# A change to a kernel

A Trainium2 kernel in raw Bass. Each change is traced through the code before it is run; then its result is given, and at the end why.

## The inputs

From the reference program:

~~~python
kernel_name = 'mk_seq_preln_d1_jaxref_r8_22c363'
_drawn_inputs = setup_inputs
def setup_inputs(seed: int=0):
    np.random.seed(seed)
    _w = jnp.asarray
    def _L0_attn_setup():
        import jax, jax.numpy as jnp
        import numpy as np
        DIM = 128
        HEADS = 16
        DIM_HEAD = 64
        SOFTCLAMP = 50.0
        def _rmsnorm(x, w):
            eps = jnp.finfo(x.dtype).eps
            var = jnp.mean(jnp.square(x), axis=-1, keepdims=True)
            return x * jax.lax.rsqrt(var + eps) * w
        def _head_rmsnorm(x, gamma):
            norm = jnp.linalg.norm(x, axis=-1, keepdims=True)
            normed = x / jnp.maximum(norm, 1e-12)
            scale = (gamma + 1.0) * DIM_HEAD ** 0.5
            return normed * scale[None, :, None, :]
        key = jax.random.key(seed)
        ks = jax.random.split(key, 7)
        b, n = (4, 256)
        di = HEADS * DIM_HEAD
        s = 0.02
        return {'tokens': jax.random.normal(ks[0], (b, n, DIM), dtype=jnp.float32), 'norm_w': jnp.ones((DIM,), dtype=jnp.float32), 'Wq': jax.random.normal(ks[1], (DIM, di), dtype=jnp.float32) * s, 'Wkv': jax.random.normal(ks[2], (DIM, 2 * di), dtype=jnp.float32) * s, 'Wo': jax.random.normal(ks[3], (di, DIM), dtype=jnp.float32) * s, 'q_gamma': jnp.zeros((HEADS, DIM_HEAD), dtype=jnp.float32), 'k_gamma': jnp.zeros((HEADS, DIM_HEAD), dtype=jnp.float32)}
    _L0_attn_in = _L0_attn_setup()
    def _L0_ffn_setup():
        import jax, jax.numpy as jnp
        import numpy as np
        def _binarize(w):
            alpha = jax.lax.stop_gradient(jnp.mean(jnp.abs(w), axis=1, keepdims=True))
            bw = alpha * jnp.sign(w)
            return w + jax.lax.stop_gradient(bw - w)
        key = jax.random.key(seed)
        k1, k2, k3, k4, k5 = jax.random.split(key, 5)
        D, H = (128, 512)
        x = jax.random.normal(k1, (64, 196, D), dtype=jnp.float32)
        w1 = jax.random.normal(k2, (H, D), dtype=jnp.float32) * 0.02
        b1 = jax.random.normal(k3, (H,), dtype=jnp.float32) * 0.02
        w2 = jax.random.normal(k4, (D, H), dtype=jnp.float32) * 0.02
        b2 = jax.random.normal(k5, (D,), dtype=jnp.float32) * 0.02
        return {'x': x, 'w1': w1, 'b1': b1, 'w2': w2, 'b2': b2}
    _L0_ffn_in = _L0_ffn_setup()
    _d = {'L0_attn_tokens': _L0_attn_in['tokens'], 'L0_attn_norm_w': _L0_attn_in['norm_w'], 'L0_attn_Wq': _L0_attn_in['Wq'], 'L0_attn_Wkv': _L0_attn_in['Wkv'], 'L0_attn_Wo': _L0_attn_in['Wo'], 'L0_attn_q_gamma': _L0_attn_in['q_gamma'], 'L0_attn_k_gamma': _L0_attn_in['k_gamma'], 'L0_ffn_w1': _L0_ffn_in['w1'], 'L0_ffn_b1': _L0_ffn_in['b1'], 'L0_ffn_w2': _L0_ffn_in['w2'], 'L0_ffn_b2': _L0_ffn_in['b2']}
    _x0 = _d['L0_attn_tokens']
    _d['L0_attn_tokens'] = jax.random.normal(jax.random.fold_in(jax.random.key(seed), 1), (32, 256, 128), dtype=_x0.dtype)
    del _x0
    return _d
def setup_inputs(seed=0):
    import zlib
    import numpy as np
    out = dict(_drawn_inputs(seed))
    spreads = {'L0_attn_norm_w': (1.0, 0.6), 'L0_attn_q_gamma': (0.0, 0.8), 'L0_attn_k_gamma': (0.0, 0.8)}
    factors = {'L0_attn_Wq': 3.321,
     'L0_attn_Wkv': 2.939,
     'L0_attn_Wo': 2.93,
     'L0_ffn_b1': 8.0,
     'L0_ffn_b2': 2.775}
    for name, (base, spread) in spreads.items():
        noise = np.random.default_rng([zlib.crc32(name.encode()), seed]).standard_normal(out[name].shape)
        drawn = base * np.exp(spread * noise) if base else spread * noise
        out[name] = jnp.asarray(drawn.astype(out[name].dtype))
    for name, factor in factors.items():
        out[name] = (out[name] * factor).astype(out[name].dtype)
    return out
~~~

## The kernel

This version passes the check below. Parts that the changes do not touch are left out, as marked.

~~~python
import concourse.bass as bass
from concourse import mybir
from contextlib import ExitStack
BATCH, SEQ, DIM = 32, 256, 128
HEADS, DH = 16, 64
HIDDEN = 512
P = 128
TOK = 2 * SEQ
GROUPS = BATCH * SEQ // TOK
NTT = TOK // P
PAIRS = HEADS // 2
INNER = HEADS * DH
QKT = 2 * PAIRS
HT = HIDDEN // P
VECS = 2 * PAIRS + HT + 2
MOM, STEPS = 4, 8
KT = SEQ // P
WSCALE = 64.0
SOFTCLAMP = 50.0
LN_EPS = 1e-5
RMS_EPS = 1.1920928955078125e-07
NORM_FLOOR = 1e-12
RSQRT_MAGIC = 0x5F3759DF
NEWTON_STEPS = 10
PREP, FIN, NORM = "prep", "fin", "norm"
def _jobs(group, kind, *indices):
    return [(group, kind, i) for i in indices]
def _norm(group, j):
    return [(group, "nq", j), (group, "nk", j)]
SLOTS = [
# ... lines 31 to 44 left out
     _jobs(PREP, "v", 6), _jobs(PREP, "v", 7)],
    [_norm(PREP, 0), [], [], _jobs(FIN, "y", 0), _jobs(FIN, "ty", 0)],
]
NEWTON_AT = [(5, 4), (6, 0), (6, 2)]
NORM_PARTS_AT = (6, 3)
SS_ORDER = (0, 1, 3, 2)
BY_SCALAR = ("qk", "v")
FIRST = (_jobs(PREP, "x", 0)
         + [job for n, i in enumerate(SS_ORDER) for job in _jobs(PREP, "qk", *range(4 * i, 4 * i + 4))
            + _jobs(PREP, "v", 2 * n, 2 * n + 1) + _jobs(PREP, "ss", i)]
         + _norm(PREP, 0))
LAST = (_jobs(FIN, "ob", *range(8)) + _jobs(FIN, "wo", 0) + _jobs(FIN, "ta", 0) + _jobs(FIN, "t2", 0)
        + _jobs(FIN, "h", *range(HT)) + _jobs(FIN, "y", 0) + _jobs(FIN, "ty", 0))
def slot_jobs(slot, prep, fin):
    keep = {NORM: True, PREP: prep, FIN: fin}
    return [[job for job in part if keep[job[0]]] for part in SLOTS[slot]]
def iteration_jobs(prep, fin):
    return [job[1:] for s in range(PAIRS) for part in slot_jobs(s, prep, fin) for job in part]
FULL = iteration_jobs(True, True)
# ... lines 64 to 67 left out
    def __init__(self, at, later=0):
        self.at = at
# ... lines 70 to 72 left out
def first_job(kind, i):
    return Job(FIRST.index((PREP, kind, i)))
def job_of(g, kind, i, prep=True, fin=True):
    at = iteration_jobs(prep, fin).index((kind, i))
# ... lines 77 to 79 left out
START_LAST = START1 + (GROUPS - 2) * len(FULL) + len(iteration_jobs(False, True))
# ... lines 81 to 86 left out
def build(nc, x, wq, wkv, wo, w1, w2, vectors, sel32, sel16, out):
    f32, f16, bf16, i32 = mybir.dt.float32, mybir.dt.float16, mybir.dt.bfloat16, mybir.dt.int32
    ALU = mybir.AluOpType
    ACT = mybir.ActivationFunctionType
    AX = mybir.AxisListType
    x_g = x.rearrange("(g s) (t p) d -> g p s t d", s=2, p=P)
    out_g = out.rearrange("(g s) (t p) d -> g p s t d", s=2, p=P)
    with ExitStack() as ctx:
        def sb(name, shape, dt=f32):
            return ctx.enter_context(nc.sbuf_tensor(name, shape, dt))
        def sem(name):
            return ctx.enter_context(nc.semaphore(name))
        consts = sb("consts", [P, P + 4 * 32 + PAIRS * 32 + 2])
        ident = consts[:, 0:P]
        sum_sel = consts[:, P:P + 128].rearrange("p (i m) -> p i m", i=4)
        den_sel = consts[:, 2 * P:2 * P + PAIRS * 32].rearrange("p (j m) -> p j m", j=PAIRS)
        neg_mask = consts[:, 2 * P + PAIRS * 32:2 * P + PAIRS * 32 + 2]
        spread = sb("spread", [P, 2, QKT, P], bf16)
        w_hi = sb("w_hi", [P, 3 * INNER], f16)
        w_lo = sb("w_lo", [P, 3 * INNER], f16)
        wo_sb = sb("wo_sb", [P, PAIRS, DIM])
        sgn1T = sb("sgn1T", [P, HIDDEN], f16)
        sgn2T = sb("sgn2T", [P, HT, P])
        small = sb("small", [P, VECS + HT + 1])
        gq, gk = small[:, 0:PAIRS], small[:, PAIRS:2 * PAIRS]
        b1_sb = small[:, 2 * PAIRS:2 * PAIRS + HT]
        b2_sb, nw = small[:, VECS - 2:VECS - 1], small[:, VECS - 1:VECS]
        alpha1, alpha2 = small[:, VECS:VECS + HT], small[:, VECS + HT:VECS + HT + 1]
        minus_half = sb("minus_half", [P, TOK])
        quarter = sb("quarter", [P, 2, NTT])
        x_in = [sb(f"x_in{b}", [P, NTT, DIM]) for b in range(2)]
        stat1 = sb("stat1", [P, NTT, 6])
# ... lines 119 to 123 left out
        raw = sb("raw", [P, QKT + 4, TOK])
        squares = sb("squares", [P, 4, TOK])
# ... lines 126 to 134 left out
        q_high = [sb(f"q_high{b}", [P, 2, TOK], f16) for b in range(2)]
        q_low = [sb(f"q_low{b}", [P, 2, TOK], f16) for b in range(2)]
        probs = [[sb(f"probs{b}{e}", [P, 2 * KT * SEQ]) for e in range(2)] for b in range(2)]
        o_sb = sb("o_sb", [P, PAIRS + 2, TOK])
        rden = sb("rden", [P, SEQ])
        part_d = sb("part_d", [P, SEQ], bf16)
        rd3 = sb("rd3", [P, SEQ], bf16)
# ... lines 142 to 150 left out
        hid = sb("hid", [P, HT, TOK])
        yT = sb("yT", [P, TOK])
        out_sb = sb("out_sb", [P, NTT, DIM])
        score = ctx.enter_context(nc.psum_tensor("score", [P, 2, 2 * KT * SEQ], f32))
        work = ctx.enter_context(nc.psum_tensor("work", [P, 2, TOK], f32))
        o_ps = ctx.enter_context(nc.psum_tensor("o_ps", [P, TOK], f32))
        den_ps = ctx.enter_context(nc.psum_tensor("den_ps", [P, 2 * SEQ], f32))
        weights_loaded = sem("weights_loaded")
        setup_step = sem("setup_step")
        signs_turned = sem("signs_turned")
        x_loaded = [sem(f"x_loaded{b}") for b in range(2)]
        res_loaded = sem("res_loaded")
        stored = sem("stored")
        work_full = sem("work_full")
# ... lines 165 to 170 left out
        highs_ready = sem("highs_ready")
        lows_ready = sem("lows_ready")
        rnorm_parts = sem("rnorm_parts")
        scores_full = sem("scores_full")
        scores_taken = sem("scores_taken")
        probs_ready = sem("probs_ready")
        pv_done = sem("pv_done")
        o_taken = sem("o_taken")
        rden_parts = sem("rden_parts")
        row_stats2 = sem("row_stats2")
# ... lines 181 to 185 left out
        x_high = sem("x_high")
        x1_high = sem("x1_high")
        block = ctx.enter_context(nc.Block())
        SETUP_STEPS = 17
        def taken(eng, job):
            eng.wait_ge(work_taken[job.bank], job.turn + 1)
        def run(eng, first, iteration, last):
            first()
            iteration(0, 0, True, False)
            with eng.Fori(0, (GROUPS - 2) // 2) as k:
                iteration(k * 2 + 1, 1, True, True)
                iteration(k * 2 + 2, 0, True, True)
            iteration(GROUPS - 1, 1, False, True)
            last()
        @block.sync
        def _(sp):
            flat = raw[:, :, :].rearrange("p t n -> p (t n)")
            sp.dma_start(x_in[0][:, :, :].rearrange("p (s t) d -> p s t d", s=2), x_g[0]).then_inc(x_loaded[0], 16)
            for dst, src in (
                (small[:, 0:VECS], vectors),
                (flat[:, 0:INNER], wq),
                (flat[:, INNER:3 * INNER], wkv),
                (flat[:, 3 * INNER:3 * INNER + HIDDEN].rearrange("p (t d) -> p t d", t=HT),
                 w1.rearrange("(t p) d -> p t d", p=P)),
                (flat[:, 3 * INNER + HIDDEN:3 * INNER + 2 * HIDDEN], w2),
                (consts[:, :], sel32),
                (spread[:, :, :, :].rearrange("p a t m -> p (a t m)"), sel16),
                (wo_sb[:, :, :], wo.rearrange("(j p) d -> p j d", p=P)),
            ):
                sp.dma_start(dst, src).then_inc(weights_loaded, 16)
            def load_x(g, b):
                sp.dma_start(x_in[b][:, :, :].rearrange("p (s t) d -> p s t d", s=2), x_g[g])\
                    .then_inc(x_loaded[b], 16)
            def first():
                load_x(1, 1)
            def store(g):
                sp.dma_start(out_g[g], out_sb[:, :, :].rearrange("p (s t) d -> p s t d", s=2)).then_inc(stored, 16)
            def iteration(g, b, prep, fin):
                if fin:
                    if not (isinstance(g, int) and g == 1):
                        sp.wait_ge(x1_normed, g * NTT - NTT)
                    sp.dma_start(x_res[:, :, :].rearrange("p (s t) d -> p s t d", s=2), x_g[g - 1])\
                        .then_inc(res_loaded, 16)
                if prep and not (isinstance(g, int) and g == GROUPS - 2):
                    sp.wait_ge(x_normed, g * NTT + NTT)
                    load_x(g + 2, b)
                if fin:
                    taken(sp, job_of(g, "ty", 0, prep, fin))
                    store(g - 1)
            first()
            iteration(0, 0, True, False)
            with sp.Fori(0, (GROUPS - 4) // 2) as k:
                iteration(k * 2 + 1, 1, True, True)
                iteration(k * 2 + 2, 0, True, True)
            iteration(GROUPS - 3, 1, True, True)
            iteration(GROUPS - 2, 0, True, True)
            iteration(GROUPS - 1, 1, False, True)
            sp.wait_ge(x1_normed, (GROUPS - 1) * NTT)
            sp.dma_start(x_res[:, :, :].rearrange("p (s t) d -> p s t d", s=2), x_g[GROUPS - 1])\
                .then_inc(res_loaded, 16)
            taken(sp, last_job("ty", 0))
            store(GROUPS - 1)
            sp.wait_ge(stored, 16 * GROUPS)
        @block.gpsimd
        def _(pool):
            pool.memset(minus_half[:, :], -0.5).then_inc(halves_ready, 1)
            pool.memset(quarter[:, 0, :], 0.25 * (1.0 + RMS_EPS)).then_inc(halves_ready, 1)
            pool.memset(quarter[:, 1, :], 0.25).then_inc(halves_ready, 1)
            pool.wait_ge(halves_ready, 3)
            def row_power(n, stat, mom, scaled, eps, row_stats, steps, ready, result):
                mean, diff, dev, var = (mom[:, i, :] for i in range(MOM))
                fourth = quarter[:, 0 if scaled != 1.0 else 1, :]
                tt, ts = nc.gpsimd.tensor_tensor, nc.gpsimd.tensor_scalar
                pool.wait_ge(row_stats, n * NTT + NTT)
                tt(mean, stat[:, :, 1], stat[:, :, 4], ALU.add).then_inc(steps, 1)
                tt(diff, stat[:, :, 1], stat[:, :, 4], ALU.subtract).then_inc(steps, 1)
                tt(dev, stat[:, :, 2], stat[:, :, 5], ALU.add).then_inc(steps, 1)
                pool.wait_ge(steps, n * STEPS + 3)
                tt(diff, diff, diff, ALU.mult).then_inc(steps, 1)
                ts(mean, mean, 0.5, None, ALU.mult).then_inc(steps, 1)
                ts(dev, dev, scaled / DIM, eps, ALU.mult, ALU.add).then_inc(steps, 1)
                pool.wait_ge(steps, n * STEPS + 6)
                tt(diff, diff, fourth, ALU.mult).then_inc(steps, 1)
                pool.wait_ge(steps, n * STEPS + 7)
                tt(var, dev, diff, ALU.add).then_inc(steps, 1)
                pool.wait_ge(steps, n * STEPS + 8)
                tt(result, var, minus_half[:, 0:NTT], ALU.pow).then_inc(ready, 1)
                pool.wait_ge(ready, n + 1)
            def ln1_power(n):
                row_power(n, stat1, mom1, 1.0 + RMS_EPS, RMS_EPS * LN_EPS, row_stats1, moments1, rms1_ready, rms1[:, :])
            def lows(g, j):
                b = j % 2
                pool.wait_ge(highs_ready, (g * PAIRS + j) * 6 + 6)
                for unit, high, low, across in ((k_unit, k_both, k_both, True), (q_unit, q_high, q_low, False)):
                    for e in range(2):
                        own = slice(e * DH, (e + 1) * DH)
                        to = slice((1 - e) * DH, (2 - e) * DH) if across else own
                        nc.gpsimd.tensor_tensor(low[b][to, e, :], unit[own, :], high[b][own, e, :], ALU.subtract)\
                            .then_inc(lows_ready, 1)
                pool.wait_ge(lows_ready, (g * PAIRS + j) * 4 + 4)
            def ln2_power(n):
                row_power(n, stat2, mom2, 1.0, LN_EPS, row_stats2, moments2, rstd2_ready, rstd2[:, :])
            def first():
                ln1_power(0)
                lows(0, 0)
            def iteration(g, b, prep, fin):
                for j in range(PAIRS):
                    if j == 0 and prep:
                        ln1_power(g + 1)
                    if j < PAIRS - 1:
                        lows(g, j + 1)
                    elif prep:
                        lows(g + 1, 0)
                    if j == 4 and fin:
                        ln2_power(g - 1)
            def last():
                ln2_power(GROUPS - 1)
            run(pool, first, iteration, last)
        @block.scalar
        def _(act):
            def take(job, kind, i, parity):
                bank = work[:, job.bank, :]
                act.wait_ge(work_full, job.number + 1)
                if kind == "v":
                    t, c = i // 2, (i % 2) * TOK
                    last_read = nc.scalar.activation(v_sb[parity][:, t, c:c + TOK], bank, ACT.Copy, scale=1.0 / WSCALE)
                else:
                    nc.scalar.activation(raw[:, raw_place(i, parity), :], bank, ACT.Copy)
                    last_read = nc.scalar.activation(squares[:, i % 4, :], bank, ACT.Square)
                last_read.then_inc(work_taken[job.bank], 1)
            def gelu(n, last_h):
                taken(act, last_h)
                nc.scalar.activation(hid[:, :, :], hid[:, :, :], ACT.Gelu).then_inc(gelu_done, 1)
            def take_o(g, j, parity):
                act.wait_ge(pv_done, g * PAIRS + (j + 1))
                nc.scalar.activation(o_sb[:, o_place(j, parity), :], o_ps[:, :], ACT.Copy).then_inc(o_taken, 1)
            def first():
                for n, (_, kind, i) in enumerate(FIRST):
                    if kind in BY_SCALAR:
                        take(Job(n), kind, i, 0)
            def iteration(g, b, prep, fin):
# ... lines 327 to 330 left out
                for j in range(PAIRS):
# ... lines 332 to 340 left out
                    for e in range(2):
                        act.wait_ge(scores_taken, g * (2 * PAIRS) + (2 * j + e + 1))
                        nc.scalar.activation(probs[j % 2][e][:, :], probs[j % 2][e][:, :], ACT.Exp,
                                             scale=SOFTCLAMP * DH ** -0.5).then_inc(probs_ready, 1)
                        takes(phases[3 + e])
                    if j:
# ... lines 347 to 351 left out
            def last():
                take_o(GROUPS - 1, PAIRS - 1, 1)
                gelu(GROUPS - 1, last_job("h", HT - 1))
            run(act, first, iteration, last)
        @block.tensor
        def _(pe):
            pe.wait_ge(setup_step, SETUP_STEPS)
            flat = raw[:, :, :].rearrange("p t n -> p (t n)")
            for t in range(HT):
                nc.tensor.transpose(work[:, 0, t * P:(t + 1) * P],
                                    flat[:, 3 * INNER + t * P:3 * INNER + (t + 1) * P], ident)
            for t in range(HT):
                last_turn = nc.tensor.transpose(work[:, 1, t * P:(t + 1) * P],
                                                flat[:, 3 * INNER + HIDDEN + t * P:3 * INNER + HIDDEN + (t + 1) * P],
                                                ident)
            last_turn.then_inc(signs_turned, 1)
            pe.wait_ge(setup_step, SETUP_STEPS + 2)
            def job(this, find, kind, i, group, parity):
                bank = work[:, this.bank, :]
                if not (isinstance(this.turn, int) and this.turn == 0):
                    pe.wait_ge(work_taken[this.bank], this.turn)
                def needs(*earlier):
                    others = [of for of in earlier if of.bank != this.bank]
                    if others:
                        taken(pe, max(others, key=lambda of: of.at))
                if kind == "x":
                    pe.wait_ge(x_normed, group * NTT + NTT)
                    for t in range(NTT):
                        mm = nc.tensor.transpose(bank[:, t * P:(t + 1) * P], xn[:, t, :], ident)
                elif kind == "qk":
# ... lines 382 to 432 left out
            def scores(g, j, e):
# ... lines 434 to 437 left out
                for s in range(2):
                    for kt in range(KT):
# ... lines 440 to 443 left out
                        mm = nc.tensor.matmul(score[:, e, c:c + SEQ], keys,
                                              q_low[j % 2][:, e, s * SEQ:(s + 1) * SEQ], start=False, stop=True)
                mm.then_inc(scores_full, 1)
            def values(g, j, parity, s):
                if s == 0:
                    pe.wait_ge(probs_ready, g * (2 * PAIRS) + (2 * j + 2))
                    if not (isinstance(g, int) and g == 0 and j == 0):
                        pe.wait_ge(o_taken, g * PAIRS + j)
                for kt in range(KT):
                    c = (s * KT + kt) * SEQ
# ... lines 454 to 457 left out
            def denominators(g, j):
                if j == 0 and not (isinstance(g, int) and g == 0):
                    pe.wait_ge(rden_parts, g * 6 - 5)
                for kt in range(KT):
                    for s in range(2):
                        c = (s * KT + kt) * SEQ
                        for e in range(2):
                            q = 32 * (2 * e + s)
                            mm = nc.tensor.matmul(den_ps[q:q + 32, 0:SEQ], den_sel[:, j, :],
                                                  probs[j % 2][e][:, c:c + SEQ], start=(j == 0 and kt == 0),
                                                  stop=(j == PAIRS - 1 and kt == KT - 1))
                mm.then_inc(pv_done, 1)
            def first():
                for n, (_, kind, i) in enumerate(FIRST):
                    job(Job(n), first_job, kind, i, 0, 0)
            def iteration(g, b, prep, fin):
                def find(kind, i):
                    return job_of(g, kind, i, prep, fin)
                def jobs(part):
                    for kind_of, kind, i in part:
                        group = {NORM: g, PREP: g + 1, FIN: g - 1}[kind_of]
                        job(find(kind, i), find, kind, i, group, b if kind_of == NORM else 1 - b)
                for j in range(PAIRS):
                    phases = slot_jobs(j, prep, fin)
                    unit = (g, j - 1, b) if j else (g - 1, PAIRS - 1, 1 - b)
                    has_unit = j > 0 or not (isinstance(g, int) and g == 0)
                    jobs(phases[0])
                    for e in range(2):
                        scores(g, j, e)
                        jobs(phases[1 + e])
                    for s in range(2):
                        if has_unit:
                            values(*unit, s)
                        jobs(phases[3 + s])
                    if has_unit:
                        denominators(unit[0], unit[1])
            def last():
                for s in range(2):
                    values(GROUPS - 1, PAIRS - 1, 1, s)
                denominators(GROUPS - 1, PAIRS - 1)
                for _, kind, i in LAST:
                    job(last_job(kind, i), last_job, kind, i, GROUPS - 1, 1)
            run(pe, first, iteration, last)
        @block.vector
        def _(dve):
            flat = raw[:, :, :].rearrange("p t n -> p (t n)")
            w_raw = flat[:, 0:3 * INNER]
            w1_raw = flat[:, 3 * INNER:3 * INNER + HIDDEN]
            w2_raw = flat[:, 3 * INNER + HIDDEN:3 * INNER + 2 * HIDDEN]
            neg1 = squares[:, 0, 0:HIDDEN]
            neg2 = squares[:, 1, 0:HIDDEN]
            dve.wait_ge(weights_loaded, 16 * 8)
            step = [0]
            def done(instruction):
                step[0] += 1
                instruction.then_inc(setup_step, 1)
            done(nc.vector.tensor_scalar(w_raw, w_raw, nw, WSCALE, ALU.mult, ALU.mult))
            done(nc.vector.tensor_scalar(gq, gq, 1.0, DH ** 0.5, ALU.add, ALU.mult))
            done(nc.vector.tensor_scalar(gk, gk, 1.0, DH ** 0.5, ALU.add, ALU.mult))
            done(nc.vector.tensor_reduce(alpha1, w1_raw.rearrange("p (t d) -> p t d", t=HT), AX.X, ALU.add,
                                         apply_absolute_value=True))
            done(nc.vector.tensor_reduce(alpha2, w2_raw, AX.X, ALU.add, apply_absolute_value=True))
            done(nc.vector.tensor_scalar(neg1, w1_raw, 0.0, None, ALU.is_lt))
            done(nc.vector.tensor_scalar(neg2, w2_raw, 0.0, None, ALU.is_lt))
            dve.wait_ge(setup_step, 7)
            done(nc.vector.tensor_copy(w_hi[:, :], w_raw))
            done(nc.vector.tensor_scalar(alpha1, alpha1, 1.0 / DIM, None, ALU.mult))
            done(nc.vector.tensor_scalar(alpha2, alpha2, 1.0 / HIDDEN, None, ALU.mult))
            done(nc.vector.scalar_tensor_tensor(w1_raw, w1_raw, 0.0, neg1, ALU.is_gt, ALU.subtract))
            done(nc.vector.scalar_tensor_tensor(w2_raw, w2_raw, 0.0, neg2, ALU.is_gt, ALU.subtract))
            for b in range(2):
                done(nc.vector.memset(q_low[b][DH:P, 0, :], 0.0))
                done(nc.vector.memset(q_low[b][0:DH, 1, :], 0.0))
            dve.wait_ge(setup_step, 8)
            done(nc.vector.tensor_tensor(w_lo[:, :], w_raw, w_hi[:, :], ALU.subtract))
            assert step[0] == SETUP_STEPS
            dve.wait_ge(signs_turned, 1)
            done(nc.vector.tensor_copy(sgn1T[:, :], work[:, 0, :]))
            done(nc.vector.tensor_copy(sgn2T[:, :, :].rearrange("p t m -> p (t m)"), work[:, 1, :]))
            dve.wait_ge(setup_step, step[0])
            def ln1_stats(n, parity):
                dve.wait_ge(x_loaded[parity], n * 8 + (16 - 8 * parity))
                for t in range(NTT):
                    nc.vector.bn_stats(stat1[:, t, :], x_in[parity][:, t, :]).then_inc(row_stats1, 1)
            def ln1_apply(n, parity):
                dve.wait_ge(rms1_ready, n + 1)
                for t in range(NTT):
                    nc.vector.tensor_scalar(xn[:, t, :], x_in[parity][:, t, :], mom1[:, 0, t:t + 1], rms1[:, t:t + 1],
                                            ALU.subtract, ALU.mult).then_inc(x_normed, 1)
            def split3(target, part, rows, counter, base, at):
                if at:
                    dve.wait_ge(counter, base + at)
                nc.vector.tensor_copy(part, rows).then_inc(counter, 1)
                dve.wait_ge(counter, base + (at + 1))
                nc.vector.scalar_tensor_tensor(rows, part, neg_mask[:, 0:1], rows, ALU.mult, ALU.add)\
                    .then_inc(counter, 1)
# ... lines 554 to 564 left out
            def norm_newton(n, turn):
                at = n * NEWTON_STEPS + 3 * turn
                dve.wait_ge(rnorm_steps, at + 1)
                nc.vector.scalar_tensor_tensor(newton[:, :], rnorm[:, :], -0.5, rnorm[:, :], ALU.mult, ALU.mult)\
                    .then_inc(rnorm_steps, 1)
                dve.wait_ge(rnorm_steps, at + 2)
                nc.vector.tensor_tensor(newton[:, :], newton[:, :], sumsq[:, :], ALU.mult).then_inc(rnorm_steps, 1)
                dve.wait_ge(rnorm_steps, at + 3)
                nc.vector.scalar_tensor_tensor(rnorm[:, :], newton[:, :], 1.5, rnorm[:, :], ALU.add, ALU.mult)\
                    .then_inc(rnorm_steps, 1)
            def norm_parts(n, parity):
                dve.wait_ge(rnorm_steps, n * NEWTON_STEPS + NEWTON_STEPS)
                split3(rn3[parity][:, :], part_n[:, :], rnorm[:, :], rnorm_parts, n * 5, 0)
            def halves(g, j):
                b = j % 2
                u = g * PAIRS + j
                for unit, high in ((k_unit, k_both), (q_unit, q_high)):
                    for e in range(2):
                        own = slice(e * DH, (e + 1) * DH)
                        nc.vector.tensor_copy(high[b][own, e, :], unit[own, :]).then_inc(highs_ready, 1)
                dve.wait_ge(highs_ready, u * 6 + 4)
                for e in range(2):
                    own, far = slice(e * DH, (e + 1) * DH), slice((1 - e) * DH, (2 - e) * DH)
                    nc.vector.tensor_copy(q_high[b][far, e, :], q_high[b][own, e, :]).then_inc(highs_ready, 1)
            def denominators(n):
                dve.wait_ge(pv_done, n * PAIRS + PAIRS)
                nc.vector.reciprocal(rden[:, :], den_ps[:, 0:SEQ]).then_inc(rden_parts, 1)
                split3(rd3[:, :], part_d[:, :], rden[:, :], rden_parts, n * 6, 1)
            def take(job, kind, i, group, parity):
# ... lines 594 to 629 left out
                elif kind == "ty":
                    if not (isinstance(group, int) and group == 0):
                        dve.wait_ge(stored, group * 16)
                    last = nc.vector.tensor_tensor(out_sb[:, :, :].rearrange("p t d -> p (t d)"), bank,
                                                   x1[:, :, :].rearrange("p t d -> p (t d)"), ALU.add)
                last.then_inc(work_taken[job.bank], 1)
                if kind == "ta":
                    ln2(job, group)
                if kind == "ss" and i == SS_ORDER[-1]:
                    norm_guess(group, job)
            def ln2(job, group):
                taken(dve, job)
                for t in range(NTT):
                    nc.vector.bn_stats(stat2[:, t, :], x1[:, t, :]).then_inc(row_stats2, 1)
            def ln2_apply(group):
                dve.wait_ge(rstd2_ready, group + 1)
                for t in range(NTT):
                    nc.vector.tensor_scalar(xn2[:, t, :], x1[:, t, :], mom2[:, 0, t:t + 1], rstd2[:, t:t + 1],
                                            ALU.subtract, ALU.mult).then_inc(x1_normed, 1)
            def first():
                ln1_stats(0, 0)
                ln1_apply(0, 0)
                for n, (_, kind, i) in enumerate(FIRST):
                    if kind == "nq":
                        for turn in range(3):
                            norm_newton(0, turn)
                        norm_parts(0, 0)
                    if kind not in BY_SCALAR:
                        take(Job(n), kind, i, 0, 0)
                units_landed(first_job("nq", 0), first_job("nk", 0))
                halves(0, 0)
            def units_landed(*jobs):
                for job in jobs:
                    taken(dve, job)
            def iteration(g, b, prep, fin):
                def takes(part):
                    for kind_of, kind, i in part:
                        if kind in BY_SCALAR:
                            continue
                        if kind == "t2":
                            ln2_apply(g - 1)
                        group = {NORM: g, PREP: g + 1, FIN: g - 1}[kind_of]
                        take(job_of(g, kind, i, prep, fin), kind, i, group, b if kind_of == NORM else 1 - b)
                        if kind == "nk":
                            units_landed(job_of(g, "nq", i, prep, fin), job_of(g, "nk", i, prep, fin))
                            halves(group, i)
                for j in range(PAIRS):
                    phases = slot_jobs(j, prep, fin)
                    if j == 0 and prep:
                        ln1_stats(g + 1, 1 - b)
                    for phase in range(5):
                        if j == 0 and phase == 4 and prep:
                            ln1_apply(g + 1, 1 - b)
                        takes(phases[phase])
                        if prep and (j, phase) in NEWTON_AT:
                            norm_newton(g + 1, NEWTON_AT.index((j, phase)))
                        if prep and (j, phase) == NORM_PARTS_AT:
                            norm_parts(g + 1, 1 - b)
                    if j == 0 and not (isinstance(g, int) and g == 0):
                        denominators(g - 1)
            def last():
                denominators(GROUPS - 1)
                for _, kind, i in LAST:
                    if kind == "t2":
                        ln2_apply(GROUPS - 1)
                    take(last_job(kind, i), kind, i, GROUPS - 1, 1)
# ... lines 696 to 723 left out
        b2.reshape(P, 1), norm_w.reshape(P, 1)], axis=1))
def kernel(L0_attn_tokens, L0_attn_norm_w, L0_attn_Wq, L0_attn_Wkv, L0_attn_Wo, L0_attn_q_gamma, L0_attn_k_gamma,
# ... lines 726 to 733 left out
    small = [_np.asarray(a) for a in (L0_attn_norm_w, L0_attn_q_gamma, L0_attn_k_gamma, L0_ffn_b1, L0_ffn_b2)]
# ... lines 735 to 740 left out
    for name, a in given.items():
        a = _np.ascontiguousarray(a)
        arrays[f"in_{name}_dram"] = a
        args.append(nc.dram_tensor(f"in_{name}_dram", a.shape, _mybir.dt.from_np(a.dtype), kind="ExternalInput").ap())
    out = nc.dram_tensor("out_dram", (BATCH, SEQ, DIM), _mybir.dt.float32, kind="ExternalOutput").ap()
# ... lines 746 to 749 left out
~~~

## The check

Each version is built for the chip and then run in the instruction-level simulator with its race detector on. The run must end, and the outputs must be finite and agree with the reference within bounds. A version can fail by a data race, a semaphore race, a deadlock, NaN or inf, wrong values, a read of memory that it has not written, or a refusal by the build. The simulator fills memory that was never written with NaN and refuses most reads of bytes that still belong to an earlier tile. The race detector takes semaphore waits and drains, with what follows from them, as order. Queue order serves between TensorE's matmuls and transposes, except in the row-tile case below; on another engine it does not order a compute instruction's write after an earlier compute instruction's read, whatever the distance. It also counts as data races, when nothing orders them, two engines on one PSUM bank and 32-partition quadrant, reads included; two matmuls from different row tiles of one tiling mode into one bank and quadrant; and two Pool instructions in which different Q7 cores both read or both write the same 16 partitions, the cores being counted from each operand's start partition. A wait on an engine's compute instruction covers its earlier compute instructions. Most reads of SBUF or PSUM bytes last written under another tensor's name are refused, padding included.

## Change 1, to the kernel above

~~~diff
--- before.py
+++ after.py
@@ -45,14 +45,17 @@
      _jobs(PREP, "v", 6), _jobs(PREP, "v", 7)],
     [_norm(PREP, 0), [], [], _jobs(FIN, "y", 0), _jobs(FIN, "ty", 0)],
 ]
-NEWTON_AT = [(5, 4), (6, 0), (6, 2)]
-NORM_PARTS_AT = (6, 3)
+VECTOR_WORK = {
+    (0, 0): ["stats"], (0, 3): ["apply"], (1, 0): ["denominators"],
+    (5, 3): ["newton0"], (6, 0): ["newton1"], (6, 1): ["newton2"], (6, 2): ["parts"],
+}
+LN2_POWER_SLOT = 4
 SS_ORDER = (0, 1, 3, 2)
 BY_SCALAR = ("qk", "v")
 FIRST = (_jobs(PREP, "x", 0)
-         + [job for n, i in enumerate(SS_ORDER) for job in _jobs(PREP, "qk", *range(4 * i, 4 * i + 4))
-            + _jobs(PREP, "v", 2 * n, 2 * n + 1) + _jobs(PREP, "ss", i)]
-         + _norm(PREP, 0))
+         + _jobs(PREP, "qk", 0, 1, 2, 3) + _jobs(PREP, "ss", 0) + _jobs(PREP, "qk", 4, 5, 6, 7) + _jobs(PREP, "ss", 1)
+         + _jobs(PREP, "qk", 12, 13, 14, 15) + _jobs(PREP, "ss", 3) + _jobs(PREP, "qk", 8, 9, 10, 11)
+         + _jobs(PREP, "ss", 2) + _jobs(PREP, "v", *range(8)) + _norm(PREP, 0))
 LAST = (_jobs(FIN, "ob", *range(8)) + _jobs(FIN, "wo", 0) + _jobs(FIN, "ta", 0) + _jobs(FIN, "t2", 0)
         + _jobs(FIN, "h", *range(HT)) + _jobs(FIN, "y", 0) + _jobs(FIN, "ty", 0))
 def slot_jobs(slot, prep, fin):
@@ -112,7 +115,7 @@
         b1_sb = small[:, 2 * PAIRS:2 * PAIRS + HT]
         b2_sb, nw = small[:, VECS - 2:VECS - 1], small[:, VECS - 1:VECS]
         alpha1, alpha2 = small[:, VECS:VECS + HT], small[:, VECS + HT:VECS + HT + 1]
-        minus_half = sb("minus_half", [P, TOK])
+        minus_half = sb("minus_half", [P, NTT])
         quarter = sb("quarter", [P, 2, NTT])
         x_in = [sb(f"x_in{b}", [P, NTT, DIM]) for b in range(2)]
         stat1 = sb("stat1", [P, NTT, 6])
@@ -135,6 +138,7 @@
         q_high = [sb(f"q_high{b}", [P, 2, TOK], f16) for b in range(2)]
         q_low = [sb(f"q_low{b}", [P, 2, TOK], f16) for b in range(2)]
         probs = [[sb(f"probs{b}{e}", [P, 2 * KT * SEQ]) for e in range(2)] for b in range(2)]
+        key_sums = sb("key_sums", [P, 2, 2, SEQ])
         o_sb = sb("o_sb", [P, PAIRS + 2, TOK])
         rden = sb("rden", [P, SEQ])
         part_d = sb("part_d", [P, SEQ], bf16)
@@ -155,9 +159,19 @@
         work = ctx.enter_context(nc.psum_tensor("work", [P, 2, TOK], f32))
         o_ps = ctx.enter_context(nc.psum_tensor("o_ps", [P, TOK], f32))
         den_ps = ctx.enter_context(nc.psum_tensor("den_ps", [P, 2 * SEQ], f32))
-        weights_loaded = sem("weights_loaded")
-        setup_step = sem("setup_step")
+        consts_loaded = sem("consts_loaded")
+        vectors_loaded = sem("vectors_loaded")
+        w_loaded = [sem("wq_loaded"), sem("wk_loaded"), sem("wv_loaded")]
+        ffn_loaded = sem("ffn_loaded")
+        spread_loaded = sem("spread_loaded")
+        wo_loaded = sem("wo_loaded")
+        scales_ready = sem("scales_ready")
+        w_high = sem("w_high")
+        w_low = sem("w_low")
+        sign_steps = sem("sign_steps")
         signs_turned = sem("signs_turned")
+        signs_taken = sem("signs_taken")
+        zeros_ready = sem("zeros_ready")
         x_loaded = [sem(f"x_loaded{b}") for b in range(2)]
         res_loaded = sem("res_loaded")
         stored = sem("stored")
@@ -174,6 +188,7 @@
         scores_full = sem("scores_full")
         scores_taken = sem("scores_taken")
         probs_ready = sem("probs_ready")
+        sums_ready = sem("sums_ready")
         pv_done = sem("pv_done")
         o_taken = sem("o_taken")
         rden_parts = sem("rden_parts")
@@ -186,7 +201,9 @@
         x_high = sem("x_high")
         x1_high = sem("x1_high")
         block = ctx.enter_context(nc.Block())
-        SETUP_STEPS = 17
+        SIGN_STEPS = 8
+        w_raw = [probs[0][0], probs[0][1], probs[1][0]]
+        w1_raw, w2_raw = probs[1][1][:, 0:HIDDEN], probs[1][1][:, HIDDEN:2 * HIDDEN]
         def taken(eng, job):
             eng.wait_ge(work_taken[job.bank], job.turn + 1)
         def run(eng, first, iteration, last):
@@ -199,25 +216,17 @@
             last()
         @block.sync
         def _(sp):
-            flat = raw[:, :, :].rearrange("p t n -> p (t n)")
             sp.dma_start(x_in[0][:, :, :].rearrange("p (s t) d -> p s t d", s=2), x_g[0]).then_inc(x_loaded[0], 16)
-            for dst, src in (
-                (small[:, 0:VECS], vectors),
-                (flat[:, 0:INNER], wq),
-                (flat[:, INNER:3 * INNER], wkv),
-                (flat[:, 3 * INNER:3 * INNER + HIDDEN].rearrange("p (t d) -> p t d", t=HT),
-                 w1.rearrange("(t p) d -> p t d", p=P)),
-                (flat[:, 3 * INNER + HIDDEN:3 * INNER + 2 * HIDDEN], w2),
-                (consts[:, :], sel32),
-                (spread[:, :, :, :].rearrange("p a t m -> p (a t m)"), sel16),
-                (wo_sb[:, :, :], wo.rearrange("(j p) d -> p j d", p=P)),
-            ):
-                sp.dma_start(dst, src).then_inc(weights_loaded, 16)
+            sp.dma_start(consts[:, :], sel32).then_inc(consts_loaded, 16)
+            sp.dma_start(w_raw[1][:, :], wkv[:, 0:INNER]).then_inc(w_loaded[1], 16)
+            sp.dma_start(w_raw[2][:, :], wkv[:, INNER:2 * INNER]).then_inc(w_loaded[2], 16)
+            sp.dma_start(w2_raw, w2).then_inc(ffn_loaded, 16)
             def load_x(g, b):
                 sp.dma_start(x_in[b][:, :, :].rearrange("p (s t) d -> p s t d", s=2), x_g[g])\
                     .then_inc(x_loaded[b], 16)
             def first():
                 load_x(1, 1)
+                sp.dma_start(wo_sb[:, :, :], wo.rearrange("(j p) d -> p j d", p=P)).then_inc(wo_loaded, 16)
             def store(g):
                 sp.dma_start(out_g[g], out_sb[:, :, :].rearrange("p (s t) d -> p s t d", s=2)).then_inc(stored, 16)
             def iteration(g, b, prep, fin):
@@ -252,6 +261,11 @@
             pool.memset(quarter[:, 0, :], 0.25 * (1.0 + RMS_EPS)).then_inc(halves_ready, 1)
             pool.memset(quarter[:, 1, :], 0.25).then_inc(halves_ready, 1)
             pool.wait_ge(halves_ready, 3)
+            for b in range(2):
+                pool.memset(q_low[b][DH:P, 0, :], 0.0).then_inc(zeros_ready, 1)
+                pool.wait_ge(zeros_ready, 2 * b + 1)
+                pool.memset(q_low[b][0:DH, 1, :], 0.0).then_inc(zeros_ready, 1)
+                pool.wait_ge(zeros_ready, 2 * b + 2)
             def row_power(n, stat, mom, scaled, eps, row_stats, steps, ready, result):
                 mean, diff, dev, var = (mom[:, i, :] for i in range(MOM))
                 fourth = quarter[:, 0 if scaled != 1.0 else 1, :]
@@ -283,6 +297,14 @@
                         nc.gpsimd.tensor_tensor(low[b][to, e, :], unit[own, :], high[b][own, e, :], ALU.subtract)\
                             .then_inc(lows_ready, 1)
                 pool.wait_ge(lows_ready, (g * PAIRS + j) * 4 + 4)
+            def sums(g, j):
+                for e in range(2):
+                    pool.wait_ge(probs_ready, g * (2 * PAIRS) + (2 * j + e + 1))
+                    if e == 0 and not (isinstance(g, int) and g == 0 and j == 0):
+                        pool.wait_ge(pv_done, g * PAIRS + j)
+                    tiles = probs[j % 2][e][:, :].rearrange("p (s k q) -> p s k q", s=2, k=KT)
+                    nc.gpsimd.tensor_tensor(key_sums[:, e, :, :], tiles[:, :, 0, :], tiles[:, :, 1, :], ALU.add)\
+                        .then_inc(sums_ready, 1)
             def ln2_power(n):
                 row_power(n, stat2, mom2, 1.0, LN_EPS, row_stats2, moments2, rstd2_ready, rstd2[:, :])
             def first():
@@ -296,13 +318,24 @@
                         lows(g, j + 1)
                     elif prep:
                         lows(g + 1, 0)
-                    if j == 4 and fin:
+                    if j == LN2_POWER_SLOT and fin:
                         ln2_power(g - 1)
+                    sums(g, j)
             def last():
                 ln2_power(GROUPS - 1)
             run(pool, first, iteration, last)
         @block.scalar
         def _(act):
+            act.dma_start(small[:, 0:VECS], vectors).then_inc(vectors_loaded, 16)
+            act.dma_start(w_raw[0][:, :], wq).then_inc(w_loaded[0], 16)
+            act.dma_start(w1_raw.rearrange("p (t d) -> p t d", t=HT), w1.rearrange("(t p) d -> p t d", p=P))\
+                .then_inc(ffn_loaded, 16)
+            act.dma_start(spread[:, :, :, :].rearrange("p a t m -> p (a t m)"), sel16).then_inc(spread_loaded, 16)
+            act.wait_ge(scales_ready, 1)
+            for part in range(3):
+                act.wait_ge(w_loaded[part], 16)
+                nc.scalar.activation(w_hi[:, part * INNER:(part + 1) * INNER], w_raw[part][:, :], ACT.Copy, scale=nw)\
+                    .then_inc(w_high, 1)
             def take(job, kind, i, parity):
                 bank = work[:, job.bank, :]
                 act.wait_ge(work_full, job.number + 1)
@@ -355,17 +388,12 @@
             run(act, first, iteration, last)
         @block.tensor
         def _(pe):
-            pe.wait_ge(setup_step, SETUP_STEPS)
-            flat = raw[:, :, :].rearrange("p t n -> p (t n)")
-            for t in range(HT):
-                nc.tensor.transpose(work[:, 0, t * P:(t + 1) * P],
-                                    flat[:, 3 * INNER + t * P:3 * INNER + (t + 1) * P], ident)
-            for t in range(HT):
-                last_turn = nc.tensor.transpose(work[:, 1, t * P:(t + 1) * P],
-                                                flat[:, 3 * INNER + HIDDEN + t * P:3 * INNER + HIDDEN + (t + 1) * P],
-                                                ident)
-            last_turn.then_inc(signs_turned, 1)
-            pe.wait_ge(setup_step, SETUP_STEPS + 2)
+            def turn_signs():
+                pe.wait_ge(sign_steps, SIGN_STEPS)
+                for n, signs in enumerate((w1_raw, w2_raw)):
+                    for t in range(HT):
+                        last_turn = nc.tensor.transpose(score[:, n, t * P:(t + 1) * P], signs[:, t * P:(t + 1) * P], ident)
+                last_turn.then_inc(signs_turned, 1)
             def job(this, find, kind, i, group, parity):
                 bank = work[:, this.bank, :]
                 if not (isinstance(this.turn, int) and this.turn == 0):
@@ -375,6 +403,8 @@
                     if others:
                         taken(pe, max(others, key=lambda of: of.at))
                 if kind == "x":
+                    if isinstance(group, int) and group == 0:
+                        pe.wait_ge(consts_loaded, 16)
                     pe.wait_ge(x_normed, group * NTT + NTT)
                     for t in range(NTT):
                         mm = nc.tensor.transpose(bank[:, t * P:(t + 1) * P], xn[:, t, :], ident)
@@ -458,18 +488,23 @@
             def denominators(g, j):
                 if j == 0 and not (isinstance(g, int) and g == 0):
                     pe.wait_ge(rden_parts, g * 6 - 5)
-                for kt in range(KT):
-                    for s in range(2):
-                        c = (s * KT + kt) * SEQ
-                        for e in range(2):
-                            q = 32 * (2 * e + s)
-                            mm = nc.tensor.matmul(den_ps[q:q + 32, 0:SEQ], den_sel[:, j, :],
-                                                  probs[j % 2][e][:, c:c + SEQ], start=(j == 0 and kt == 0),
-                                                  stop=(j == PAIRS - 1 and kt == KT - 1))
+                pe.wait_ge(sums_ready, g * (2 * PAIRS) + (2 * j + 2))
+                for s in range(2):
+                    for e in range(2):
+                        q = 32 * (2 * e + s)
+                        mm = nc.tensor.matmul(den_ps[q:q + 32, 0:SEQ], den_sel[:, j, :], key_sums[:, e, s, :],
+                                              start=(j == 0), stop=(j == PAIRS - 1))
                 mm.then_inc(pv_done, 1)
             def first():
                 for n, (_, kind, i) in enumerate(FIRST):
+                    if (kind, i) in (("qk", 0), ("v", 0)):
+                        pe.wait_ge(w_low, 2 if kind == "qk" else 3)
+                    if (kind, i) == ("nq", 0):
+                        pe.wait_ge(spread_loaded, 16)
+                        turn_signs()
                     job(Job(n), first_job, kind, i, 0, 0)
+                pe.wait_ge(wo_loaded, 16)
+                pe.wait_ge(signs_taken, 2)
             def iteration(g, b, prep, fin):
                 def find(kind, i):
                     return job_of(g, kind, i, prep, fin)
@@ -500,41 +535,38 @@
             run(pe, first, iteration, last)
         @block.vector
         def _(dve):
-            flat = raw[:, :, :].rearrange("p t n -> p (t n)")
-            w_raw = flat[:, 0:3 * INNER]
-            w1_raw = flat[:, 3 * INNER:3 * INNER + HIDDEN]
-            w2_raw = flat[:, 3 * INNER + HIDDEN:3 * INNER + 2 * HIDDEN]
-            neg1 = squares[:, 0, 0:HIDDEN]
-            neg2 = squares[:, 1, 0:HIDDEN]
-            dve.wait_ge(weights_loaded, 16 * 8)
-            step = [0]
-            def done(instruction):
-                step[0] += 1
-                instruction.then_inc(setup_step, 1)
-            done(nc.vector.tensor_scalar(w_raw, w_raw, nw, WSCALE, ALU.mult, ALU.mult))
-            done(nc.vector.tensor_scalar(gq, gq, 1.0, DH ** 0.5, ALU.add, ALU.mult))
-            done(nc.vector.tensor_scalar(gk, gk, 1.0, DH ** 0.5, ALU.add, ALU.mult))
-            done(nc.vector.tensor_reduce(alpha1, w1_raw.rearrange("p (t d) -> p t d", t=HT), AX.X, ALU.add,
-                                         apply_absolute_value=True))
-            done(nc.vector.tensor_reduce(alpha2, w2_raw, AX.X, ALU.add, apply_absolute_value=True))
-            done(nc.vector.tensor_scalar(neg1, w1_raw, 0.0, None, ALU.is_lt))
-            done(nc.vector.tensor_scalar(neg2, w2_raw, 0.0, None, ALU.is_lt))
-            dve.wait_ge(setup_step, 7)
-            done(nc.vector.tensor_copy(w_hi[:, :], w_raw))
-            done(nc.vector.tensor_scalar(alpha1, alpha1, 1.0 / DIM, None, ALU.mult))
-            done(nc.vector.tensor_scalar(alpha2, alpha2, 1.0 / HIDDEN, None, ALU.mult))
-            done(nc.vector.scalar_tensor_tensor(w1_raw, w1_raw, 0.0, neg1, ALU.is_gt, ALU.subtract))
-            done(nc.vector.scalar_tensor_tensor(w2_raw, w2_raw, 0.0, neg2, ALU.is_gt, ALU.subtract))
-            for b in range(2):
-                done(nc.vector.memset(q_low[b][DH:P, 0, :], 0.0))
-                done(nc.vector.memset(q_low[b][0:DH, 1, :], 0.0))
-            dve.wait_ge(setup_step, 8)
-            done(nc.vector.tensor_tensor(w_lo[:, :], w_raw, w_hi[:, :], ALU.subtract))
-            assert step[0] == SETUP_STEPS
-            dve.wait_ge(signs_turned, 1)
-            done(nc.vector.tensor_copy(sgn1T[:, :], work[:, 0, :]))
-            done(nc.vector.tensor_copy(sgn2T[:, :, :].rearrange("p t m -> p (t m)"), work[:, 1, :]))
-            dve.wait_ge(setup_step, step[0])
+            def scales():
+                dve.wait_ge(vectors_loaded, 16)
+                nc.vector.tensor_scalar(nw, nw, WSCALE, None, ALU.mult).then_inc(scales_ready, 1)
+                nc.vector.tensor_scalar(gq, gq, 1.0, DH ** 0.5, ALU.add, ALU.mult).then_inc(scales_ready, 1)
+                nc.vector.tensor_scalar(gk, gk, 1.0, DH ** 0.5, ALU.add, ALU.mult).then_inc(scales_ready, 1)
+                dve.wait_ge(scales_ready, 3)
+            def weights_low(part):
+                dve.wait_ge(w_high, part + 1)
+                cols = slice(part * INNER, (part + 1) * INNER)
+                nc.vector.scalar_tensor_tensor(w_lo[:, cols], w_raw[part][:, :], nw, w_hi[:, cols], ALU.mult,
+                                               ALU.subtract).then_inc(w_low, 1)
+            def signs():
+                dve.wait_ge(ffn_loaded, 32)
+                neg1, neg2 = hid[:, 0, :], hid[:, 1, :]
+                nc.vector.tensor_reduce(alpha1, w1_raw.rearrange("p (t d) -> p t d", t=HT), AX.X, ALU.add,
+                                        apply_absolute_value=True).then_inc(sign_steps, 1)
+                nc.vector.tensor_reduce(alpha2, w2_raw, AX.X, ALU.add, apply_absolute_value=True)\
+                    .then_inc(sign_steps, 1)
+                nc.vector.tensor_scalar(neg1, w1_raw, 0.0, None, ALU.is_lt).then_inc(sign_steps, 1)
+                nc.vector.tensor_scalar(neg2, w2_raw, 0.0, None, ALU.is_lt).then_inc(sign_steps, 1)
+                dve.wait_ge(sign_steps, 4)
+                nc.vector.tensor_scalar(alpha1, alpha1, 1.0 / DIM, None, ALU.mult).then_inc(sign_steps, 1)
+                nc.vector.tensor_scalar(alpha2, alpha2, 1.0 / HIDDEN, None, ALU.mult).then_inc(sign_steps, 1)
+                nc.vector.scalar_tensor_tensor(w1_raw, w1_raw, 0.0, neg1, ALU.is_gt, ALU.subtract)\
+                    .then_inc(sign_steps, 1)
+                nc.vector.scalar_tensor_tensor(w2_raw, w2_raw, 0.0, neg2, ALU.is_gt, ALU.subtract)\
+                    .then_inc(sign_steps, 1)
+            def signs_out():
+                dve.wait_ge(signs_turned, 1)
+                nc.vector.tensor_copy(sgn1T[:, :], score[:, 0, 0:HIDDEN]).then_inc(signs_taken, 1)
+                nc.vector.tensor_copy(sgn2T[:, :, :].rearrange("p t m -> p (t m)"), score[:, 1, 0:HT * P])\
+                    .then_inc(signs_taken, 1)
             def ln1_stats(n, parity):
                 dve.wait_ge(x_loaded[parity], n * 8 + (16 - 8 * parity))
                 for t in range(NTT):
@@ -648,16 +680,26 @@
                                             ALU.subtract, ALU.mult).then_inc(x1_normed, 1)
             def first():
                 ln1_stats(0, 0)
+                scales()
+                weights_low(0)
                 ln1_apply(0, 0)
+                dve.wait_ge(consts_loaded, 16)
                 for n, (_, kind, i) in enumerate(FIRST):
+                    if (kind, i) == ("ss", 0):
+                        weights_low(2)
+                    if (kind, i) == ("ss", 1):
+                        signs()
                     if kind == "nq":
                         for turn in range(3):
                             norm_newton(0, turn)
                         norm_parts(0, 0)
                     if kind not in BY_SCALAR:
                         take(Job(n), kind, i, 0, 0)
+                    if kind == "x":
+                        weights_low(1)
                 units_landed(first_job("nq", 0), first_job("nk", 0))
                 halves(0, 0)
+                signs_out()
             def units_landed(*jobs):
                 for job in jobs:
                     taken(dve, job)
@@ -675,18 +717,21 @@
                             halves(group, i)
                 for j in range(PAIRS):
                     phases = slot_jobs(j, prep, fin)
-                    if j == 0 and prep:
-                        ln1_stats(g + 1, 1 - b)
                     for phase in range(5):
-                        if j == 0 and phase == 4 and prep:
-                            ln1_apply(g + 1, 1 - b)
                         takes(phases[phase])
-                        if prep and (j, phase) in NEWTON_AT:
-                            norm_newton(g + 1, NEWTON_AT.index((j, phase)))
-                        if prep and (j, phase) == NORM_PARTS_AT:
-                            norm_parts(g + 1, 1 - b)
-                    if j == 0 and not (isinstance(g, int) and g == 0):
-                        denominators(g - 1)
+                        for what in VECTOR_WORK.get((j, phase), ()):
+                            if what == "denominators":
+                                if not (isinstance(g, int) and g == 0):
+                                    denominators(g - 1)
+                            elif prep:
+                                if what == "stats":
+                                    ln1_stats(g + 1, 1 - b)
+                                elif what == "apply":
+                                    ln1_apply(g + 1, 1 - b)
+                                elif what == "parts":
+                                    norm_parts(g + 1, 1 - b)
+                                else:
+                                    norm_newton(g + 1, int(what[-1]))
             def last():
                 denominators(GROUPS - 1)
                 for _, kind, i in LAST:
~~~

### Trace

1. The hunks, in order.
- Constants: `VECTOR_WORK` replaces `NEWTON_AT`; `FIRST` moves all "v" jobs after the "ss" jobs.
- `minus_half` shrinks to `[P, NTT]`; `key_sums` `[P,2,2,SEQ]` is new.
- Separate load and step semaphores replace `weights_loaded` and `setup_step`; `sums_ready` and `zeros_ready` are new.
- `w_raw`, `w1_raw`, `w2_raw` now alias the four `probs` tiles.
- SP: fewer loads, `wo` on `wo_loaded`.
- Pool: `q_low` memsets, new `sums(g, j)`.
- ACT: four DMAs, three `w_hi` casts.
- PE: `turn_signs` into `score`, `denominators` reads `key_sums`, new waits in `first`.
- DVE: `scales`, `weights_low`, `signs`, `signs_out`; loop work moved.

2. Shapes. `probs` tiles are `[128, 2*2*256 = 1024]` fp32 and `INNER` = 1024, so each weight part fits; w1 and w2 take 512 columns each. SBUF changes by +4096 B for `key_sums` and −2032 B for `minus_half`; the total cannot be formed. `minus_half[:, 0:NTT]` stays in range. All new Pool operands lie in SBUF.

3. Weight setup. `scales` waits `vectors_loaded` 16, and its first instruction scales `nw`. ACT waits `scales_ready` ≥ 1 and `w_loaded[part]` ≥ 16, one DMA each. `weights_low(part)` waits `w_high` ≥ part+1, after the DVE's own `scales_ready` ≥ 3. The DVE order is low(0), low(1) after take "x", low(2) before take ("ss",0). PE waits `w_low` ≥ 2 before ("qk",0) and ≥ 3 before ("v",0). Is there a cycle? low(2) needs only ACT's preamble, which needs only `scales`; none forms. `ffn_loaded` collects one SP and one ACT DMA and is waited at the full 32.

4. Reuse of `probs` after setup. Who orders the first writes of scores into `probs` after the setup reads? The writer waits on scores from PE (its lines are left out). PE has passed `w_low` ≥ 3, which covers all `w_hi` casts through `w_high`, and `signs_taken` ≥ 2, which follows `signs_turned` and hence the transposes of `probs[1][1]`. Every later score matmul follows these waits, so the aliasing is ordered.

5. `turn_signs`. `score` is `[P,2,1024]`: `score[:,0,0:512]` is bank 0 of the tensor, `score[:,1,0:512]` bank 2. PE waits `sign_steps` ≥ 8; `signs` makes 4+4 increments. `signs_out` waits `signs_turned`, and `pe.wait_ge(signs_taken, 2)` holds the first score matmul back. `neg1`, `neg2` in `hid` are read before `sign_steps` reaches 8, and all "h" jobs follow that PE wait.

6. `q_low` zeros. Pool waits on `zeros_ready` after each memset. `lows(0,0)` follows in the same queue, so `lows_ready` carries the order to the PE reader.

7. `sums` against PE reads of `key_sums`. `sums(0,0)` waits `probs_ready` 1, 2 and raises `sums_ready` to 2; `denominators(0,0)` waits 2. `sums(0,1)` waits `pv_done` ≥ 1, raised by `denominators(0,0)`. For (5,3): `pv_done` ≥ 43 is unit 42's denominators, and PE waits `sums_ready` 88 for unit 43. The last unit waits 256 = 128·2. The single buffer is guarded both ways. Overwriting `probs[j%2]` two units later is tied to `pv_done`, if the left-out wait is there, and `pv_done` now also covers the sums.

8. Pool neighbours. `sums` uses partitions 0–127 on all operands, so each core stays on its own partitions. `lows` has cross-partition operands but ends with `pool.wait_ge(lows_ready, ...)` before `sums`. After `sums` comes `lows(g, j+2)` with no wait on `sums_ready`, but the two touch different tensors: `probs`, `key_sums` against `k_unit`, `k_both`, `q_*`. The rule as stated names "the same 16 partitions" read or written by different cores. In `lows`, `unit[64:128]` counts cores 0–3 from partition 64, whereas `sums` reads partitions 64–127 with cores 4–7. Does anything order them? `lows(g, j+2)` waits `highs_ready` ≥ (j+2)·6+6, from `halves`, which follows the PE jobs "nq", "nk". Whether those jobs come after `denominators(g, j)`, the only waiter on `sums_ready`, depends on `SLOTS`.

9. That order on PE. In slot j, `scores(g,j)` needs `lows(g,j)`; `denominators(g,j-1)` closes slot j. `sums(g,j)` is waited at the end of slot j+1. `halves(g,j+2)` must precede `scores(g,j+2)`. In the one printed slot (7), `_norm(PREP,0)` sits in phase 0, a full slot ahead of its scores at slot 0 of the next group. So `lows(g+1,0)` waits on jobs at slot 7 phase 0, issued after `denominators(g,5)` but before `denominators(g,6)`. On Pool, `sums(g,6)` directly precedes `ln1_power`-free `lows(g+1,0)` at j=7. No wait there covers `sums(g,6)`. `sums` e=1 reads partitions 64–79 with core 4; `lows` e=1 reads `unit[64:128]` partitions 64–79 with core 0. Likewise `sums` writes partitions 64–127 with cores 4–7 while `low[b][64:128, 0]` is written with cores 0–3. The author's waits after each `q_low` memset and at the ends of `lows` and `row_power` guard disjoint bytes in just this way: `q_low[b][DH:P,0]` and `q_low[b][0:DH,1]` share nothing. Inside `lows`, though, `k_both[b][64:128,0]` is written by cores 0–3 and `q_low[b][64:128,1]` also by cores 0–3, so the four instructions agree with a partition-wide rule. `sums` is the first unguarded full-width neighbour.

10. Deadlock on Pool's order. At j=6 Pool runs `lows(g,7)`, then `sums(g,6)` needing `pv_done` of unit 5, raised at the end of slot 6. At j=7 `lows(g+1,0)` is needed only at the next slot 0. At j=0 `ln1_power(g+1)` needs stats from DVE at (0,0), then `lows(g,1)`; DVE waits `rms1_ready` at (0,3), and Pool's previous `sums(g-1,7)` needs only the end of slot 7. `ln2_power` at j=4 precedes `sums(g,4)`; its "ta" slot is left out. No cycle appears in the printed lines.

11. DVE `denominators(g-1)` at (1,0). It waits `pv_done` ≥ 8g, raised at the end of slot 0. PE's `denominators(g,0)` at the end of slot 1 waits `rden_parts` ≥ 6g−5, the reciprocal of group g−1. The DVE reaches it after phase 0 of slot 1. If "ob" jobs sit at slot 1 phase 0 a cycle would form; those lines, and the slots of "ss" relative to `newton0` at (5,3), are left out.

12. Accumulation. Four quadrants q = 0, 64, 32, 96 each get `start` at j=0. The Trainium skill, PSUM — Partial Sum Buffer, states that groups in different quadrants of one bank are independent. Summing the two key tiles first leaves the sum unchanged.

13. Weighing. Setup, aliasing and `key_sums` are closed by quoted waits. The open item is step 9: `sums` followed by `lows` with no `sums_ready` wait, certain on every schedule, and counted if the Q7 rule goes by partitions across different tensors. If the rule applies only to overlapping bytes, `pool.wait_ge(pv_done, ...)` and `pe.wait_ge(sums_ready, ...)` close everything and the version passes. The wording of the rule names partitions only, so the forecast is a data race between these Pool instructions.

Verdict before the run: it fails with a data race (chance of passing: 42 in 100).

### Result

The version failed with a data race.

~~~text
RaceCondition: Serialization hazard (Pool instruction with Q7 core 4 writing SBUF partitions 64-79 then Pool instruction with Q7 core 0 writing SBUF partitions 64-79): the earlier instruction is Pool instruction #40 and engine Pool is only synchronized with Pool instructions through #38 when the current instruction issues; two Q7 cores both reading, or both writing, the same 16 SBUF partitions at the same time can corrupt data and hang the Pool engine (seen on trn2 hardware). Make the Pool engine wait for the earlier instruction's completion before it issues the current one.
Earlier instruction:
I-204 :  PL TensorTensor wait:S[probs_ready]>=2 out=[dt.float32@key_sums_set+512:[[1024, 128], [1, 512]]] in=[dt.float32@probs01_set:[[1024, 128], [512, 2], [1, 256]], dt.float32@probs01_set+256:[[1024, 128], [512, 2], [1, 256]]] op=AluOpType.add  update:S[sums_ready]++1
Current instruction:
I-206 :  PL TensorTensor wait:S[highs_ready]>=18 out=[dt.float16@k_both0_set+65536:[[1024, 64], [1, 512]]] in=[dt.float32@k_unit_set:[[512, 64], [1, 512]], dt.float16@k_both0_set:[[1024, 64], [1, 512]]] op=AluOpType.subtract  update:S[lows_ready]++1
~~~

## Trying a fix

Steps 8 and 9 found it: I-204 (#40) is `sums(0,0)` at e=1, core 4 writing `key_sums` partitions 64-79; I-206, waiting `highs_ready` ≥ 18, is `lows(0,2)`, core 0 writing `k_both0` partitions 64-79. Pool is synchronized only through #38, before both adds of `sums(0,0)`.

~~~diff
--- before.py
+++ after.py
@@ -306,4 +306,5 @@
                     nc.gpsimd.tensor_tensor(key_sums[:, e, :, :], tiles[:, :, 0, :], tiles[:, :, 1, :], ALU.add)\
                         .then_inc(sums_ready, 1)
+                pool.wait_ge(sums_ready, g * (2 * PAIRS) + (2 * j + 2))
             def ln2_power(n):
                 row_power(n, stat2, mom2, 1.0, LN_EPS, row_stats2, moments2, rstd2_ready, rstd2[:, :])
~~~

Each `sums(g, j)` raises `sums_ready` twice, so the wait for 16g + 2j + 2 covers both adds before any following `lows` or `row_power`. The two adds themselves use matching cores. The wait needs only Pool's own earlier instructions, so it adds no cross-engine cycle, and it takes no space. The remaining risk is a fault hidden behind this early stop, chiefly the moved Vector work against left-out `SLOTS` lines; that is judged the smaller part. Chance of passing: 80 in 100.

The patched version passed the check.

The run confirms that the added wait removes the reported hazard and that no other fault showed in the simulator; the patched version was not run on a chip. The patch cures the fault: Pool waits for the second add to complete before it goes on. It gives up that add's overlap with the next Pool instruction, also before `ln1_power`, whose operands start at partition 0. A wait at the head of `lows` would leave that overlap, untested.

## Why change 1 failed

The rule comes from the check and the message: two Q7 cores both writing, or both reading, the same 16 partitions need a completion wait between them, even in different tensors. Before the change `pool.wait_ge(lows_ready, ...)` ended every `lows`, `pool.wait_ge(ready, n + 1)` every `row_power`, and `pool.wait_ge(halves_ready, 3)` the opening memsets. The new `sums` ended with no such wait.

The message reports corruption and hangs on trn2. The Trainium skill, GPSIMD Engine Reference, states that consecutive Pool instructions are no barrier between cores.

The trace in hindsight. Steps 8 and 9 decided it. Step 9 worked the pair at slot 7, `sums(g,6)` then `lows(g+1,0)`, because the other slots are left out; the first pair met is `sums(0,0)` then `lows(0,2)`, write against write.

Step 9's "the four instructions agree with a partition-wide rule" holds: counted from each operand's start, all four use cores 0–3. Step 8's bound for `lows(g, j+2)`, `highs_ready` ≥ (j+2)·6+6, is right for g = 0 only: the code's `(g * PAIRS + j) * 6 + 6` gives (8g+j+2)·6+6. The slip does not touch the argument.

Step 9 is wrong to say that the waits after each `q_low` memset all guard "in just this way". `q_low[b][DH:P, 0, :]` is written by cores 0–3 on partitions 64–127 and `q_low[b][0:DH, 1, :]` by cores 0–3 on partitions 0–63, so no two cores meet on 16 partitions and the rule asks for no wait between these two. It does ask for the memsets that start at partition 64 to be complete before the 128-partition instructions of `row_power`, and the later waits on `zeros_ready` see to that.

The result settles step 13's doubt: the rule goes by partitions across tensors. Steps 4, 7, 10 and 11 rested on left-out lines; the patched version passed, so those raised no failure in the simulator.

To carry over. When a Pool instruction is added, count the Q7 cores from the start partition of each operand, in it and in the Pool instructions around it. Where different cores would both read or both write the same 16 partitions, as with operands starting at partition 0 and at partition 64 here, check that Pool waits on the completion of the earlier instruction before issuing the later one, even when the tensors differ.
